# A change to a kernel

A Trainium2 kernel in raw Bass. Each change is traced through the code before it is run; then its result is given, and at the end why.

## The inputs

From the reference program:

~~~python
kernel_name = 'mk_lm_tower_d1_tok_ids1024_r4_c0cdb6'
~~~

The reference program's inputs, by name, type and shape:

~~~text
x: int32 [4, 1024]
L0_tok_coeff_weight: float32 [50257, 4]
L0_tok_base_embed_weight: float32 [4, 256]
L0_tok_lang_bias: float32 [4, 256]
L0_attn_Wv: float32 [256, 256]
L0_attn_bv: float32 [256]
L0_attn_Wo: float32 [256, 256]
L0_attn_bo: float32 [256]
L0_ffn_moe_router: float32 [256, 8]
L0_ffn_moe_w13: float32 [8, 256, 1024]
L0_ffn_moe_w2: float32 [8, 512, 256]
~~~

## The kernel

This version passes the check below. Parts that the changes do not touch are left out, as marked.

~~~python
import math
from contextlib import ExitStack
import concourse.bass as bass
from concourse import mybir
F32 = mybir.dt.float32
BF16 = mybir.dt.bfloat16
F16 = mybir.dt.float16
I32 = mybir.dt.int32
U32 = mybir.dt.uint32
ALU = mybir.AluOpType
ACT = mybir.ActivationFunctionType
X = mybir.AxisListType.X
ds = bass.ds
P = 128
NBATCH, S, D = 4, 1024, 256
T = NBATCH * S
NT = T // P
KT = S // P
H = 16
DK = D // H
NB = 4
NA = NB + 1
E, FF = 8, 512
PART = 32
NSPLIT = 6
HG = H // 4
XR0 = 64
XC0 = XR0 + NA
XROWS = XC0 + NB
QROWS = XROWS + NA * NA
# ... lines 31 to 33 left out
ETILES = 2 * T // P + E
# ... lines 35 to 38 left out
DE = D + E
SLOTS = T // P
# ... lines 41 to 43 left out
WIDE, BUFS, RING = 3, 2, 4
EARLY = 3
GROUPS = NBATCH * HG
GITEMS = 4 * 2 * KT
GQUADS = GITEMS // 4
ITEMS = GROUPS * GITEMS
# ... lines 50 to 56 left out
class Carve:
    def __init__(self, room):
        self.room, self.at = room, 0
    def __call__(self, name, shape, dt=F32):
# ... lines 61 to 63 left out
        view = self.room[0:shape[0], self.at:self.at + words]
        self.at += -(-words // 8) * 8
        assert self.at <= self.room.shape[1], (name, self.at, self.room.shape)
# ... lines 67 to 76 left out
        self.eng, self.sem, self.n = eng, sem, 0
# ... lines 78 to 81 left out
def attention(g, ins, out, sem, tmp, early, late, initial):
    PS, w13, w2 = g.PS, ins["w13"], ins["w2"]
    wo_s = g.shared[:, EARLY * 4 * D + RING * WIDE * 512:].rearrange("p (c d) -> p c d", c=2)
    base_s, lb_s, cst_s = early("base_s", [NB, D]), early("lb_s", [NB, D]), early("cst_s", [NB, D])
    bt, bc, msum = g.bt_ext[:, 0:D], early("bc", [NB, D]), early("msum", [NB, 2])
    wvT_s, bc_bc = early("wvT_s", [P, 2, D]), early("bc_bc", [P, 2, NB, NB])
    m5T, bv_s = early("m5T", [P, 2, NA]), early("bv_s", [P, 2])
    rep, kmov, m5_rows = early("rep", [P, 2, PART]), early("kmov", [P, 2, H, PART]), early("m5_rows", [P, 2, PART])
# ... lines 90 to 96 stand in the diff
    tmax, csum, tvar, tseed = late("tmax", [P, KT]), late("csum", [P, KT]), late("tvar", [P, KT]), late("tseed", [P, KT], I32)
    trstd, tt = late("trstd", [P, KT]), late("tt", [P, KT])
    kq = late("kq", [QROWS, H])
    z_c, xa = xtok[:, :, XC0:XROWS], xtok[:, :, XR0:XC0]
# ... lines 101 to 107 stand in the diff
    ak_mm, ak_copied, xq_copied = sem("ak_mm"), sem("ak_copied"), sem("xq_copied")
    own_mm, own_read, krb_ready = sem("own_mm"), sem("own_read"), sem("krb_ready")
    consts_ready, heads_in = sem("consts_ready"), sem("heads_in")
# ... lines 111 to 114 left out
    assert tmp.at >= XBUF * XW
    qf = tmp("qf", [P, 2, S], BF16)
    bo_wide, m_blk = tmp("bo_wide", [P, 2, H]), tmp("m_blk", [P, 2, 2, 2, NJ, NB])
# ... lines 118 to 121 left out
    z, z_blk = tmp("z", [P, 2, 4, NJ // 2, NB]), tmp("z_blk", [P, 2, 2, P])
    h1s, xn, rows = tmp("h1s", [P, 2, 2, DE]), tmp("xn", [P, 2, D]), tmp("rows", [P, 2, 2, XW], I32)
# ... lines 124 to 145 left out
    tmp.at = max(tmp.at, EXPERTS_ROOM)
# ... lines 147 to 149 left out
    u_mm, u_read, u_step, qf_ready = sem("u_mm"), sem("u_read"), sem("u_step"), sem("qf_ready")
# ... lines 151 to 156 left out
    rank_mm, rank_read, pos_ready = sem("rank_mm"), sem("rank_read"), sem("pos_ready")
# ... lines 158 to 163 left out
    blk_ready, pair_mm, pair_copied = sem("blk_ready"), sem("pair_mm"), sem("pair_copied")
# ... lines 165 to 172 left out
    pieces = []
    for e in range(E):
        for c in range(2):
# ... lines 176 to 181 stand in the diff
        piece = w_raw[:, n % WB, :]
        return piece if n < W13 else piece.rearrange("p (c d) -> p c d", c=4)
    def pieces_of(grp):
        return range(BESIDE * grp // GROUPS, BESIDE * (grp + 1) // GROUPS)
# ... lines 186 to 192 stand in the diff
    def tile_of(grp, kk):
        return KT * (grp // HG) + 2 * (grp % HG) + kk
    def sync(sp):
        out_rows = out[0:T].rearrange("(t p) d -> p t d", p=P)
# ... lines 197 to 209 left out
        def weights_and_keys():
# ... lines 211 to 213 left out
            for n in range(NB):
# ... lines 215 to 220 left out
            sp.dma_start(g.woT_s[:, :, 0:D], ins["woT"].rearrange("(c p) e -> p c e", p=P)).then_inc(later_in, 16)
            sp.dma_start(wo_s, ins["wo"].rearrange("(c p) d -> p c d", p=P)).then_inc(wo_in, 16)
            sp.wait_ge(kr_ready, 2)
# ... lines 224 to 231 stand in the diff
            sp.wait_ge(heads_ready, 1)
            for b in range(1, NBATCH):
                sp.dma_start(g.xT[0:XR0, S * b:S * b + S], g.xT[0:XR0, 0:S]).then_inc(heads_in, 16)
        if initial:
            weights_and_keys()
        for grp in range(GROUPS):
            for n in pieces_of(grp):
                load(n)
            if grp == 0:
                if initial:
# ... lines 242 to 250 left out
            load(n)
        store_x(GROUPS - 2)
        store_h(GROUPS - 1)
# ... lines 254 to 260 stand in the diff
    def tensor(pe):
        def query_product(grp, half):
            n, b, hg = 2 * grp + half, grp // HG, grp % HG
            if n >= 1:
                pe.wait_ge(u_read, n)
            if initial and half == 0 and grp == 1:
                pe.wait_ge(pair_copied, KT // 2)
            if initial and half == 0 and hg == 0:
# ... lines 269 to 272 left out
            pe.matmul(PS[:, UB, :], g.krb[:, b % 2, P * hg:P * hg + P],
                      g.xq[:, S * b + 512 * half:S * b + 512 * half + 512], start=True, stop=True).then_inc(u_mm, 1)
        def scores(u):
            if u >= BUFS:
# ... lines 277 to 283 stand in the diff
                r, k0 = slice(32 * slot, 32 * slot + 32), S * (grp // HG) + P * kt
                last = pe.matmul(PS[:, WIDE * (u % BUFS) + i, :], g.ak[r, k0:k0 + P],
                                 qf[r, grp % 2, 512 * c:512 * c + 512], start=True, stop=True)
            last.then_inc(scores_ready, 1)
        def sums(quad):
# ... lines 289 to 291 left out
            if initial and quad % (HG * GQUADS) == 0:
                pe.wait_ge(va_ready, grp // HG + 1)
            pe.wait_ge(exp_done, (4 * quad + 3) // WIDE + 1)
            for slot in range(4):
                last = pe.matmul(PS[32 * slot:32 * slot + 32, ACC, :], g.va[:, KT * (grp // HG) + kt, c, :],
                                 prob[:, (4 * quad + slot) % (RING * WIDE), :],
                                 start=kt == 0 and c == 0, stop=kt == KT - 1 and c == 1)
            last.then_inc(summed, 1)
        def fold(grp):
            pe.wait_ge(acc_copied, grp + 1)
            pe.wait_ge(u_read, min(2 * grp + 4, 2 * GROUPS))
            if grp >= 1:
# ... lines 304 to 310 stand in the diff
            batch = preparing(grp, 2)
            if batch is not None:
# ... lines 313 to 323 left out
        def tile_rows(grp, kk):
            t = tile_of(grp, kk)
            if initial and grp == 0:
# ... lines 327 to 329 left out
            if initial and grp == HG:
# ... lines 331 to 335 left out
            pe.matmul(PS[:, UB, 0:DE], g.xT[0:XROWS, P * t:P * t + P], g.resid[:], start=True, stop=False)
            pe.matmul(PS[:, UB, 0:DE], z_blk[:, grp % 2, kk, :], g.pair[:, t % KT, :], start=False, stop=True).then_inc(h_mm, 1)
        def last_residuals():
            for kk in range(2):
                t = tile_of(LAST, kk)
                pe.matmul(PS[:, kk, 0:DE], g.xT[0:XROWS, P * t:P * t + P], g.resid[:], start=True, stop=False)
        def last_rows():
            pe.wait_ge(z_placed, LAST + 1)
            for kk in range(2):
                t = tile_of(LAST, kk)
                pe.matmul(PS[:, kk, 0:DE], z_blk[:, LAST % 2, kk, :], g.pair[:, t % KT, :], start=False, stop=True).then_inc(h_mm, 1)
# ... lines 347 to 352 left out
        def rank(grp):
            pe.wait_ge(chosen_ready, grp + 1)
            pe.wait_ge(u_read, min(2 * grp + 6, 2 * GROUPS))
            batch = preparing(grp + 1, 1)
            if batch is not None:
                pe.wait_ge(xT_copied, 2 * batch + 1)
            batch = preparing(grp + 1, 2)
            if batch is not None:
# ... lines 361 to 366 stand in the diff
        def pair_product(k):
# ... lines 368 to 375 stand in the diff
            last.then_inc(pair_mm, 1)
        def router_mean():
            pe.wait_ge(later_in, 64)
            pe.wait_ge(u_read, 2)
# ... lines 380 to 382 left out
        def router_products():
# ... lines 384 to 389 left out
            for k in range(2):
                last = pe.matmul(PS[0:NB, UB, 48:48 + E], g.bcT[:, k, :], rc[:, k, :], start=k == 0, stop=k == 1)
            last.then_inc(router_mm, 1)
        def bias_rows():
            pe.wait_ge(router_copied, 4)
            for c in range(2):
                pe.matmul(PS[0:H, UB, 64:64 + DE], g.m_rep[:, :, NB], g.woT_s[:, c, :], start=c == 0, stop=False)
            pe.matmul(PS[0:H, UB, 64:64 + D], g.ones[0:1, 0:H], g.bo_s[:], start=False, stop=False)
            for c in range(2):
                last = pe.matmul(PS[0:H, UB, 64 + D:64 + DE], bo_wide[:, c, :], rc[:, c, :], start=False, stop=c == 1)
# ... lines 400 to 405 left out
        def turn_keys(batch, bank):
            pe.wait_ge(ak_ready, batch + 1)
            for t in range(KT):
# ... lines 409 to 411 left out
        def own_scores(batch, bank):
            pe.wait_ge(xT_copied, 2 * batch + 2)
            for c in range(2):
                last = pe.matmul(PS[PART * c:PART * c + H, bank, :], kq[XR0:QROWS, :],
                                 g.xT[XR0:QROWS, S * batch + 512 * c:S * batch + 512 * c + 512], start=True, stop=True)
            last.then_inc(own_mm, 1)
        def weights_and_keys():
            pe.wait_ge(dve_out, BC)
            for c in range(2):
                last = pe.transpose(PS[:, 0, NB * c:NB * c + NB], bc[:, P * c:P * c + P], g.ident[0:NB, 0:NB])
            last.then_inc(pe_step, 1)
            pe.wait_ge(dve_out, BCT)
            pe.wait_ge(wv_in, 16)
            for c in range(2):
                for k in range(2):
                    last = pe.matmul(PS[:, 1, NB * c:NB * c + NB], wvT_s[:, k, P * c:P * c + P], g.bcT[:, k, :],
                                     start=k == 0, stop=k == 1)
            last.then_inc(pe_step, 1)
            pe.wait_ge(dve_out, PROD)
            for k in range(2):
                last = pe.matmul(PS[:, 3, 0:NB * NB], g.ones[:], bc_bc[:, k].rearrange("p m n -> p (m n)"),
                                 start=k == 0, stop=k == 1)
            last.then_inc(pe_step, 1)
            pe.wait_ge(dve_out, KMOV)
            for k in range(2):
                last = pe.matmul(PS[XR0:XC0, 4, :], m5T[:, k, :], kmov[:, k].rearrange("p h r -> p (h r)"),
                                 start=k == 0, stop=k == 1)
            last.then_inc(pe_step, 1)
            for k in range(2):
                last = pe.matmul(PS[0:PART, 6, :], m5_rows[:, k, :], kmov[:, k].rearrange("p h r -> p (h r)"),
                                 start=k == 0, stop=k == 1)
            last.then_inc(pe_step, 1)
            pe.wait_ge(dve_out, MMASK)
            for k in range(2):
                last = pe.matmul(PS[:, 5, 0:H * NA], mod_sel[:], mmask[:, k].rearrange("p h n -> p (h n)"),
                                 start=k == 0, stop=k == 1)
            last.then_inc(pe_step, 1)
# ... lines 449 to 451 left out
        def after(quad):
            grp, at = quad // GQUADS, quad % GQUADS
            if initial and grp == 0:
                if at == 0:
                    router_mean()
                if at == 1:
                    router_products()
                if at == 3:
                    bias_rows()
# ... lines 461 to 468 stand in the diff
                if at == f:
                    fold(grp - 1)
                if at == f + 1:
                    turn(grp - 1)
                if at in (f + 3, second):
                    tile_rows(grp - 1, int(at == second))
            if at in (f + 7, f + 9) and 1 <= grp < GROUPS - 1:
                query_product(grp + 1, int(at == f + 9))
            if at in (8, 10) and grp == 0:
                query_product(1, int(at == 10))
            ready = max(12, f + 10)
            if at == ready and preparing(grp, 1):
                pe.wait_ge(u_read, 2 * grp + 4)
                turn_tokens(preparing(grp, 1), 0, UB)
            if at == ready and preparing(grp, 2):
                pe.wait_ge(u_read, 2 * grp + 4)
                turn_keys(preparing(grp, 2), UB)
            if at == ready and initial and grp == GROUPS - HG:
                pe.wait_ge(u_read, 2 * grp + 4)
                worst_own()
            if at == (10 if grp == LAST else 14) and grp >= 1:
                rank(grp - 1)
            if at == 15 and preparing(grp, 1):
                pe.wait_ge(rank_read, grp)
                turn_tokens(preparing(grp, 1), 1, UB)
            if at == 15 and preparing(grp, 2):
                pe.wait_ge(rank_read, grp)
                own_scores(preparing(grp, 2), UB)
        def first_gap(grp):
            return next(at for at in (1, 2, 3) if gap_follows(GQUADS * grp + at))
        def gap_follows(quad):
            return quad % 3 == 2
        if initial:
# ... lines 502 to 505 left out
            pe.wait_ge(kq_in, 16 * NA)
            pe.wait_ge(kr_copied, 1)
# ... lines 508 to 542 left out
    def gpsimd(pool):
# ... lines 544 to 554 left out
        def gather(batch):
            for t in range(KT * batch, KT * batch + KT):
                pool.indirect_dma_start(g.cw[:, t, :], None, ins["coeff"],
                                        bass.IndirectOffsetOnAxis(g.xi[:, t:t + 1].bitcast(U32), 0)).then_inc(gathered[batch], 16)
        def values(batch):
            pool.wait_ge(xtok_ready, batch + 1)
            for c in range(2):
                last = pool.tensor_copy(g.va[:, KT * batch:KT * batch + KT, c, 8 * c:8 * c + NA], xa)
            last.then_inc(va_ready, 1)
        def constants():
            step = Chain(pool, pool_step)
            own_head = g.xT[0:H, 0:S]
            step(pool.memset(g.xT[0:XR0, 0:S], 0.0))
# ... lines 568 to 580 left out
            step(pool.iota(g.iota_i[:, 0:ECOLS], [[0, ECOLS // 2], [2 * P, 2]], 2 * T, 2))
            step(pool.tensor_copy(g.spare_row[:], g.iota_i[:, 0:ECOLS]))
            step(pool.iota(g.pair_no[:], [[2 * P, NT], [1, 2]], 0, 2))
            step(pool.memset(g.blank[:], 4 * T))
            pool.sem_inc(consts_ready, 1)
        if initial:
# ... lines 587 to 595 left out
            gather(3)
            constants()
        pool.memset(z_blk[:], 0.0).then_inc(blk_zeroed, 1)
# ... lines 599 to 605 stand in the diff
            if initial and grp == GROUPS - HG:
                pool.wait_ge(krb_ready, NBATCH)
            for n in pieces_of(grp):
# ... lines 609 to 629 left out
    def scalar(act):
        token_units = {(GITEMS * HG * (batch - 1) + 4 * 12) // WIDE: batch for batch in range(1, NBATCH)} if initial else {}
        gap_units = {(GITEMS * (grp + 2) + 4 * 9) // WIDE: grp for grp in range(GROUPS - 2)}
# ... lines 633 to 635 left out
        def high(n):
            act.wait_ge(w_in[n % WB], 16 * (n // WB + 1))
            act.copy(pieces[n][1], raw(n)).then_inc(w_hi, 1)
        def exponents(batch):
            act.wait_ge(submax, batch + 1)
            act.activation(g.cw[:, KT * batch:KT * batch + KT], g.cw[:, KT * batch:KT * batch + KT], ACT.Exp).then_inc(exped, 1)
        def first_tokens():
# ... lines 643 to 648 stand in the diff
            act.wait_ge(ak_mm, 1)
            act.wait_ge(xq_set, 1)
            act.copy(g.xq[0:32, 0:S].rearrange("p (j r) -> p j r", j=NJ),
                     PS[0:32, 2, :].bitcast(BF16).rearrange("p (r j) -> p j r", j=NJ)).then_inc(xq_copied, 1)
            act.copy(g.ak[:, 0:S], PS[:, 2, :].bitcast(BF16)).then_inc(ak_copied, 1)
        if initial:
            first_tokens()
        for u in range(UNITS):
# ... lines 657 to 659 left out
            n, buf, at = len(unit_items(u)), WIDE * (u % BUFS), WIDE * (u % RING)
            act.activation(prob[:, at:at + n, :].rearrange("p n q -> p (n q)"),
# ... lines 662 to 676 left out
        act.copy(rows_h[:, LAST % 2, :, 0:D], xn[:]).then_inc(halved, 1)
# ... lines 678 to 681 left out
    def vector(dve):
        link = Chain(dve, dve_step)
        def query_features(grp, half):
# ... lines 685 to 688 left out
            dve.scalar_tensor_tensor(ures[:], u1[:], g.part_c[:, 0:1], PS[:, UB, :], ALU.mult, ALU.add).then_inc(u_read, 1)
            dve.wait_ge(u_read, n + 1)
            dve.tensor_copy(u2[:], ures[:]).then_inc(u_step, 1)
            dve.wait_ge(u_step, 2 * n + 2)
            if half == 0 and grp >= 2:
                dve.wait_ge(scores_ready, (GITEMS * (grp - 1) - 1) // WIDE + 1)
            dve.scalar_tensor_tensor(qf[:, grp % 2, 512 * half:512 * half + 512], u2[:], g.part_c[:, 1:2], ures[:],
                                     ALU.mult, ALU.add).then_inc(qf_ready, 1)
            dve.wait_ge(qf_ready, n + 1)
        def fold_out(grp):
            dve.wait_ge(folded, grp + 1)
            sums = PS[:, UB, 0:256].rearrange("p (i s r) -> p i s r", i=4, s=8)
            dve.reciprocal(rden[:], sums[:, :, :, NB]).then_inc(rden_step, 1)
            dve.wait_ge(rden_step, grp + 1)
            for c in range(2):
                sums = PS[:, UB, 0:256].rearrange("p (i c s r) -> p c s i r", i=4, c=2, s=4)
                last = dve.tensor_tensor(z[:, grp % 2, :, 4 * c:4 * c + 4, :], sums[:, c, :, :, 0:NB],
                                         rden[:].rearrange("p i (c s) -> p c s i", c=2)[:, c].unsqueeze(3).to_broadcast([P, 4, 4, NB]),
# ... lines 707 to 716 left out
        def copy_rows(grp, kk):
# ... lines 718 to 720 left out
            dve.tensor_copy(h1s[:, grp % 2, kk, :], PS[:, kk if grp == LAST else UB, 0:DE]).then_inc(h_copied, 1)
        def choose(grp):
# ... lines 723 to 733 left out
            dve.tensor_tensor(chosen[:], picked[:, 0:2, :], picked[:, 2:4, :], ALU.add).then_inc(chosen_ready, 1)
# ... lines 735 to 783 left out
        def weigh(grp):
# ... lines 785 to 788 left out
            dve.scalar_tensor_tensor(w[:, :, 1], gap[:, grp % 2, 1, :], -1.0, w[:, :, 0], ALU.add, ALU.mult).then_inc(rows_ready, 1)
        def rank_read_out(grp):
# ... lines 791 to 794 left out
            dve.tensor_tensor(place[:].rearrange("p t e -> p (t e)"), PS[:, UB, TRI:TRI + 2 * E],
                              now.rearrange("p t e -> p (t e)"), ALU.add).then_inc(rank_read, 1)
# ... lines 797 to 810 left out
        def tiles_out():
# ... lines 812 to 828 left out
            dve.tensor_tensor(row[:], over[:], g.row_no[:], ALU.add).then_inc(row_ready, 1)
# ... lines 830 to 853 left out
        def tokens_shifted(batch):
            cw = g.cw[:, KT * batch:KT * batch + KT]
            dve.wait_ge(gathered[batch], 16 * KT)
            link(dve.tensor_reduce(tmax[:], cw, X, ALU.max))
            dve.tensor_tensor(cw, cw, tmax[:].unsqueeze(2).to_broadcast([P, KT, NB]), ALU.subtract).then_inc(submax, 1)
# ... lines 859 to 870 left out
        def tokens_normal(batch):
# ... lines 872 to 882 left out
            dve.tensor_tensor(xtok[:, :, XROWS:QROWS].rearrange("p t (n m) -> p t n m", n=NA),
                              xa.unsqueeze(3).to_broadcast([P, KT, NA, NA]),
                              xa.unsqueeze(2).to_broadcast([P, KT, NA, NA]), ALU.mult).then_inc(xtok_ready, 1)
        def tokens_split(batch):
# ... lines 887 to 895 left out
            dve.tensor_copy(ak_rep[:], ak_one[:].unsqueeze(2).to_broadcast([P, KT, 4, PART])).then_inc(ak_ready, 1)
        def tokens_out(batch, half):
            dve.wait_ge(xT_mm, 2 * batch + half + 1)
            dve.tensor_copy(g.xT[XR0:QROWS, S * batch + 512 * half:S * batch + 512 * half + 512],
                            PS[XR0:QROWS, UB, :]).then_inc(xT_copied, 1)
# ... lines 901 to 910 left out
        def shift_rows(batch):
# ... lines 912 to 914 left out
            dve.tensor_scalar(g.krb[PART:PART + H, batch % 2, :], g.pat[:], shift_p[:, batch:batch + 1], None, ALU.mult).then_inc(krb_ready, 1)
        def worst_ready():
            dve.tensor_reduce(all_own[:], own[:, 2, :].unsqueeze(1), X, ALU.max).then_inc(all_ready, 1)
        def flag_out():
# ... lines 919 to 921 left out
            dve.tensor_scalar(g.flag[:], worst[:, 1:2], -1.0, 1.0, ALU.mult, ALU.add).then_inc(flag_set, 1)
        def weights_and_keys():
            def give(instruction):
                instruction.then_inc(dve_out, 1)
            dve.memset(g.krb[:], 0.0)
            dve.memset(g.ones[:], 1.0)
            dve.memset(xtok[:, :, 0:XR0], 0.0)
# ... lines 929 to 936 left out
            link(dve.tensor_tensor(base_s[:], base_s[:], lb_s[:], ALU.add))
            link(dve.tensor_scalar(cst_s[:], cst_s[:], 0.1, None, ALU.mult))
            link(dve.scalar_tensor_tensor(bt, base_s[:], float(D) ** 0.5, cst_s[:], ALU.mult, ALU.add))
            link(dve.reduce_sum(msum[:, 0:1], bt, X))
            link(dve.tensor_scalar(msum[:, 1:2], msum[:, 0:1], -1.0 / D, None, ALU.mult))
            give(dve.tensor_scalar(bc[:], bt, msum[:, 1:2], None, ALU.add))
            dve.memset(kq[XR0:QROWS, :], 0.0).then_inc(kr_ready, 1)
            dve.memset(rep[:], 0.0)
            dve.memset(m5_rows[:], 0.0)
            dve.wait_ge(pe_step, 1)
            give(dve.tensor_copy(g.bcT[:], PS[:, 0, 0:2 * NB].rearrange("p (c n) -> p c n", c=2)))
            dve.wait_ge(dve_out, BCT)
            give(dve.tensor_tensor(bc_bc[:], g.bcT[:].unsqueeze(3).to_broadcast([P, 2, NB, NB]),
                                   g.bcT[:].unsqueeze(2).to_broadcast([P, 2, NB, NB]), ALU.mult))
            dve.memset(g.xq[:].bitcast(U32), ONE_PAIR).then_inc(xq_set, 1)
            dve.wait_ge(pe_step, 2)
            dve.tensor_copy(m5T[:, :, NB:NA], bv_s[:].unsqueeze(2))
            give(dve.tensor_copy(m5T[:, :, 0:NB], PS[:, 1, 0:2 * NB].rearrange("p (c n) -> p c n", c=2)))
            dve.wait_ge(dve_out, M5T)
            link(dve.tensor_scalar(rep[:, :, 0:NSPLIT * NA].rearrange("p c (s n) -> p c s n", n=NA),
                                   m5T[:].unsqueeze(2).to_broadcast([P, 2, NSPLIT, NA]), 1.0 / DK ** 0.5, None, ALU.mult))
            dve.tensor_copy(m5_rows[:, :, 0:NSPLIT * NA].rearrange("p c (s n) -> p c s n", n=NA),
                            m5T[:].unsqueeze(2).to_broadcast([P, 2, NSPLIT, NA]))
            for c in range(2):
                last = dve.tensor_tensor(kmov[:, c], rep[:, c].unsqueeze(1).to_broadcast([P, H, PART]),
                                         head_mask[:, c].unsqueeze(2).to_broadcast([P, H, PART]), ALU.mult)
            give(last)
            for c in range(2):
                dve.tensor_tensor(mmask[:, c], m5T[:, c].unsqueeze(1).to_broadcast([P, H, NA]),
                                  head_mask[:, c].unsqueeze(2).to_broadcast([P, H, NA]), ALU.mult)
            link(dve.tensor_scalar(mod_i[:], mod_i[:], DK - 1, None, ALU.bitwise_and))
            give(dve.tensor_scalar(mod_sel[:], mod_i[:], 0.0, None, ALU.is_equal))
            dve.wait_ge(pe_step, 3)
            link(dve.tensor_scalar(g.vb[:], PS[:, 3, 0:NB * NB], 1.0 / D, None, ALU.mult))
            dve.memset(ak_one[:, :, NSPLIT * NA:PART], 0.0)
            dve.wait_ge(const_ready, 3)
            dve.tensor_copy(g.row_no[:], g.iota_p[:])
            link(dve.tensor_scalar(g.iota_p[:], g.iota_p[:], PART - 1, None, ALU.bitwise_and))
            link(dve.tensor_copy(g.part_r[:], g.iota_p[:]))
            for col, lowest in ((0, 3 * NA), (1, 5 * NA)):
                dve.tensor_scalar(g.part_c[:, col:col + 1], g.part_r[:], float(lowest), -1.0, ALU.is_ge, ALU.mult)
            dve.memset(g.pat[:], 0.0).then_inc(dve_step, 1)
            link.n += 1
            dve.wait_ge(dve_step, link.n)
            ones_at = g.pat[:].rearrange("p (h r) -> p h r", h=H)[:, :, 0:NSPLIT * NA]
            ones_at = ones_at.rearrange("p h (s n) -> p h s n", n=NA)[:, :, :, NB]
            dve.tensor_copy(ones_at, g.ident[0:H, 0:H].unsqueeze(2).to_broadcast([H, H, NSPLIT]))
# ... lines 984 to 1001 stand in the diff
            dve.wait_ge(pe_step, 6)
            dve.tensor_copy(g.m_rep[:].rearrange("p h n -> p (h n)"), PS[:, 5, 0:H * NA])
        def pair_blocks(k):
            for c in range(2):
                last = dve.tensor_tensor(m_blk[:, k % 2, c], g.m_rep[:, 2 * k:2 * k + 2, 0:NB].unsqueeze(2).to_broadcast([P, 2, NJ, NB]),
                                         g.j_mask[:, c].unsqueeze(1).unsqueeze(3).to_broadcast([P, 2, NJ, NB]), ALU.mult)
            last.then_inc(blk_ready, 1)
        def pair_out(k):
            dve.wait_ge(pair_mm, k + 1)
            dve.tensor_copy(g.pair[:, k, :], PS[:, UB, 0:DE]).then_inc(pair_copied, 1)
        def router_out():
            dve.wait_ge(later_in, 64)
            dve.wait_ge(router_mm, 1)
            dve.scalar_tensor_tensor(rc[:], PS[:, UB, 0:E].unsqueeze(1).to_broadcast([P, 2, E]), -1.0 / D, g.rt_s[:],
                                     ALU.mult, ALU.add).then_inc(router_copied, 1)
            dve.wait_ge(router_mm, 2)
            dve.tensor_copy(g.bt_ext[:, D:DE], PS[0:NB, UB, 48:48 + E]).then_inc(router_copied, 1)
            dve.tensor_copy(g.woT_s[:, :, D:DE], PS[:, UB, 16:16 + 2 * E].rearrange("p (c e) -> p c e", c=2)).then_inc(router_copied, 1)
            dve.tensor_copy(bo_wide[:], g.bo_col[:].unsqueeze(2).to_broadcast([P, 2, H])).then_inc(router_copied, 1)
            dve.wait_ge(router_mm, 3)
            dve.tensor_copy(g.resid[0:H, :], PS[0:H, UB, 64:64 + DE]).then_inc(router_copied, 1)
        def pairs_first():
            pair_blocks(0)
            pair_blocks(1)
            router_out()
# ... lines 1027 to 1037 stand in the diff
        query_features(0, 1)
        if initial:
            dve.scalar_tensor_tensor(g.krb[0:PART, 1, :], k2[:], g.part_c[0:PART, 1:2], kres[:], ALU.mult, ALU.add)
            dve.memset(g.resid[:], 0.0)
            pairs_first()
        for grp in range(GROUPS):
            if preparing(grp - 1, 1):
# ... lines 1045 to 1050 stand in the diff
                link(dve.tensor_copy(run[:, 0, 0, :], g.expert_base[:]))
            if grp >= 2:
                normalise(grp - 2)
# ... lines 1054 to 1075 left out
            if initial and grp == GROUPS - HG:
# ... lines 1077 to 1079 left out
            if grp + 1 < GROUPS:
                query_features(grp + 1, 0)
            if grp >= 1:
# ... lines 1083 to 1090 stand in the diff
                rank_read_out(grp - 1)
                places_out(grp - 1)
                normalise(grp - 1)
# ... lines 1094 to 1100 left out
            if initial and grp == GROUPS - HG:
# ... lines 1102 to 1105 left out
            dve.tensor_scalar(acc_s[:], PS[:, ACC, :], TINY, None, ALU.add).then_inc(acc_copied, 1)
# ... lines 1107 to 1125 left out
    return sync, gpsimd, lows_left, vector, scalar, tensor
def row_maxima(g, sem, tmp):
    PS = g.PS
# ... lines 1129 to 1136 stand in the diff
    def sync(sp):
# ... lines 1138 to 1146 stand in the diff
        dve.memset(xTr[:], 0.0).then_inc(zeroed, 1)
        dve.memset(u_s[:], 0.0).then_inc(zeroed, 1)
        dve.wait_ge(zeroed, 2)
        with dve.Fori(0, NBATCH) as b:
            with dve.Fori(0, KT) as q:
                t = b * KT + q
                dve.wait_ge(u_mm, t + FREE)
                dve.tensor_copy(xtile[XR0:XC0, 0, :], g.xT[XR0:XC0, ds(t * P, P)]).then_inc(tile_in, 1)
# ... lines 1155 to 1166 left out
        link = Chain(dve, taken)
        for n in range(2):
            for k in range(3):
                dve.tensor_copy(g.krb[32 * k + 32:32 * k + 32 + H, n, :], g.pat[:])
        for n in range(8):
            dve.wait_ge(turned, n + 1)
            shift = PS[0:H, n, :]
            spread = g.xq[:, S * (n // 2):S * (n // 2) + S].rearrange("p (j r) -> p r j", j=NJ)[:, 32 * (n % 2):32 * (n % 2) + 32, :]
# ... lines 1175 to 1179 left out
            dve.tensor_copy(spread[64:64 + H], part[:, 1].rearrange("p (r j) -> p r j", j=NJ))
            link(dve.tensor_copy(spread[96:96 + H], rest[:, 1].rearrange("p (r j) -> p r j", j=NJ)))
    def tensor(pe):
# ... lines 1183 to 1196 stand in the diff
                for h in range(H):
                    m = 2 + 2 * (h % 2)
                    pe.wait_ge(maxed, t * H + max(h - 1, 0) + FREE)
# ... lines 1200 to 1209 left out
def experts(g, out, sem, tmp, lows_left):
    PS = g.PS
# ... lines 1212 to 1223 left out
    assert tmp.at <= EXPERTS_ROOM
# ... lines 1225 to 1259 left out
    def gpsimd(pool):
        def gather(j):
            pool.indirect_dma_start(xs_w[:, j % XBUF, :], None, g.xrows,
                                    bass.IndirectOffsetOnAxis(g.idx_tok[:, j:j + 1].bitcast(U32), 0),
                                    bounds_check=T - 1, oob_is_err=False).then_inc(xs_in[j % XBUF], 16)
# ... lines 1265 to 1269 left out
        def scatter(m, apart):
# ... lines 1271 to 1276 left out
            pool.indirect_dma_start(out, bass.IndirectOffsetOnAxis(g.idx_tok[:, m:m + 1].bitcast(U32), 0),
                                    y_s[:, m % XBUF, :], None, bounds_check=T + 2 * P - 1, oob_is_err=True,
                                    compute_op=ALU.add).then_inc(y_out[m % 2], 16)
# ... lines 1280 to 1347 left out
    def scalar(act):
# ... lines 1349 to 1352 left out
        def copy_y(k, j):
            act.wait_ge(y_mm, j + 1)
            act.wait_ge(y_free, j + 2)
            act.copy(y_s[:, k, :], PS[:, YB[k % 2], 0:D]).then_inc(y_copied, 1)
# ... lines 1357 to 1359 left out
        def body(i, last):
            for k in range(XBUF):
# ... lines 1362 to 1365 left out
                elif k == 0:
                    act.wait_ge(hid_turned, 1)
                    act.copy(hidT[:, XBUF - 1, 0:4, :], PS[:, HTB, :].rearrange("p (c r) -> p c r", c=4)).then_inc(hi_ready, 1)
        steps(act, body)
    def vector(dve):
        def hidden(k, j, round_):
            pair = xs_w[:, k, D:XW].bitcast(F32)
            dve.wait_ge(xT_in[k], 16 * round_ + 16)
            dve.tensor_scalar(weight[:, k % 2:k % 2 + 1], g.second[:, ds(j, 1) if not isinstance(j, int) else slice(j, j + 1)],
                              pair[:, 1:2], pair[:, 0:1], ALU.mult, ALU.add).then_inc(weighed, 1)
# ... lines 1376 to 1396 left out
def tower(nc, ins, out):
    with ExitStack() as whole:
        def held(name, shape, dt=F32):
            return whole.enter_context(nc.sbuf_tensor(name, shape, dt))
        made = {}
        def sem(name):
            if name not in made:
                made[name] = whole.enter_context(nc.semaphore(name))
            return made[name]
# ... lines 1406 to 1412 stand in the diff
        g.identb = held("identb", [P, P], BF16)
        g.fold_sel = held("fold_sel", [P, 64])
        g.tri_b, g.ones_b = held("tri_b", [P, P], BF16), held("ones_b", [P, P], BF16)
        g.ones = held("ones", [P, P])
        g.iota_i, g.iota_r = held("iota_i", [P, P], I32), held("iota_r", [P, P])
        g.spare_row, g.blank = held("spare_row", [P, ECOLS]), held("blank", [P, P], I32)
        g.pair_no, g.expert_base = held("pair_no", [P, NT, 2], I32), held("expert_base", [P, E])
        g.iota_p = held("iota_p", [P, 1], I32)
        g.part_r, g.part_c, g.row_no = held("part_r", [P, 1]), held("part_c", [P, 2]), held("row_no", [P, 1])
        g.flag, g.more, g.warm = held("flag", [1, 1], I32), held("more", [1, 1], I32), held("warm", [1, 1])
        g.idx_tok, g.second = held("idx_tok", [P, ECOLS], I32), held("second", [P, ECOLS])
        g.tile_expert = held("tile_expert", [1, ECOLS + 1], I32)
        g.iota_e = g.iota_r[:, 0:E]
        g.shared = held("shared", [P, EARLY * 4 * D + RING * WIDE * 512 + 2 * D])
# ... lines 1427 to 1436 stand in the diff
        w13_room = held("w13_p", [P, E, 4 * FF])
        g.w13_p = w13_room[:].rearrange("p e f -> p (e f)").bitcast(BF16).rearrange("p (e w c f) -> p w c e f", e=E, w=2, c=2)
        g.w2_p = g.shared[:, 0:E * 4 * D].bitcast(BF16).rearrange("p (e w c d) -> p w c e d", w=2, c=4, e=E)
        room = held("room", [P, ROOM])
        met = sem("met")
        early = w13_room[:, 0:E - 1].rearrange("p e f -> p (e f)")
# ... lines 1443 to 1451 left out
        sp_a, pool_a, lows_a, dve_a, act_a, pe_a = attention(g, ins, out, sem, Carve(room[:]), Carve(early), Carve(late), True)
# ... lines 1453 to 1455 left out
        sp_b, pool_b, lows_b, dve_b, act_b, pe_b = attention(g, ins, out, sem_again, Carve(room[:]), Carve(early), Carve(late), False)
# ... lines 1457 to 1487 left out
def kernel(**inputs):
# ... lines 1489 to 1494 left out
    arrays = {
        "x_t": np.ascontiguousarray(given["x"].reshape(NT, P).T),
# ... lines 1497 to 1499 left out
        "wvT": np.ascontiguousarray(given["L0_attn_Wv"].T),
        "bv_col": np.ascontiguousarray(bv.reshape(2, P).T),
        "woT": np.ascontiguousarray(given["L0_attn_Wo"].T),
# ... lines 1503 to 1516 left out
~~~

## The check

Each version is built for the chip and then run in the instruction-level simulator with its race detector on. The run must end, and the outputs must be finite and agree with the reference within bounds. A version can fail by a data race, a semaphore race, a deadlock, NaN or inf, wrong values, a read of memory that it has not written, or a refusal by the build. The simulator fills memory that was never written with NaN and refuses most reads of bytes that still belong to an earlier tile.

## Change 1, to the kernel above

~~~diff
--- before.py
+++ after.py
@@ -90,7 +90,7 @@
     k1, k2, kres = early("k1", [PART, H * PART], BF16), early("k2", [PART, H * PART], BF16), early("kres", [PART, H * PART])
     head_i, head_mask, mmask = early("head_i", [P, 2, H], I32), early("head_mask", [P, 2, H]), early("mmask", [P, 2, H, NA])
     mod_i, mod_sel, tri_f = early("mod_i", [P, P], I32), early("mod_sel", [P, P]), early("tri_f", [P, P])
-    kn, kr = early("kn", [XC0, NA, H]), early("kr", [XC0, H * PART])
+    kn = early("kn", [XC0, NA, H])
     xtok = late("xtok", [P, KT, QROWS])
     ak_one, ak_rep = late("ak_one", [P, KT, PART], BF16), late("ak_rep", [P, KT, 4, PART], BF16)
     quad, a_res = late("quad", [P, KT, NB, NB]), late("a_res", [P, 2, KT, NA])
@@ -101,7 +101,8 @@
     pool_step = sem("a_pool_step")
     x_in, small_in, wv_in, later_in = sem("x_in"), sem("small_in"), sem("wv_in"), sem("later_in")
     const_ready, gathered = sem("const_ready"), [sem(f"gathered{b}") for b in range(NBATCH)]
-    kr_ready, kq_in, kr_copied, kr_saved = sem("kr_ready"), sem("kq_in"), sem("kr_copied"), sem("kr_saved")
+    kr_ready, kq_in, kr_copied, k_halved = sem("kr_ready"), sem("kq_in"), sem("kr_copied"), sem("k_halved")
+    kres_ready = sem("kres_ready")
     dve_out, pe_step, va_zeroed, xq_set = sem("w_dve_out"), sem("w_pe_step"), sem("va_zeroed"), sem("xq_set")
     submax, exped, xtok_ready, va_ready = sem("submax"), sem("exped"), sem("xtok_ready"), sem("va_ready")
     ak_ready, xT_mm, xT_copied = sem("ak_ready"), sem("xT_mm"), sem("xT_copied")
@@ -176,6 +177,7 @@
             pieces.append((w13[e, P * c:P * c + P, :], g.w13_p[:, 0, c, e, :], g.w13_p[:, 1, c, e, :]))
     for e in range(E):
         pieces.append((w2[e].rearrange("(c p) d -> p c d", p=P), g.w2_p[:, 0, :, e, :], g.w2_p[:, 1, :, e, :]))
+    PAIRS = {(1, 0): 4, (2, 1): 5, (3, 12): 6, (3, 13): 7}
     W13 = 2 * E
     BESIDE = W13 + EARLY
     def raw(n):
@@ -186,7 +188,7 @@
     def unit_items(u):
         return range(WIDE * u, min(WIDE * u + WIDE, ITEMS))
     def place_of(item):
-        return item // GITEMS, item % GITEMS // 8, item % 8 // 4, item % 4
+        return item // GITEMS, item % (GITEMS // 2) // 4, item % GITEMS // (GITEMS // 2), item % 4
     def preparing(grp, step):
         batch = grp // HG + 1
         return batch if initial and grp % HG == step and batch < NBATCH else None
@@ -224,8 +226,6 @@
             for n in range(NA):
                 sp.dma_start(kq[XROWS + NA * n:XROWS + NA * n + NA, :],
                              kn[XR0:XC0, n, :]).then_inc(kq_in, 16)
-            sp.wait_ge(kr_copied, 1)
-            sp.dma_start(g.kr_rows, kr[XR0:XC0, :]).then_inc(kr_saved, 16)
             sp.wait_ge(router_copied, 3)
             sp.dma_start(g.resid[XC0:XROWS, :], g.bt_ext[:]).then_inc(ex_in, 16)
         def heads_of_batches():
@@ -254,7 +254,6 @@
         store_x(GROUPS - 1)
         if initial:
             sp.wait_ge(heads_in, 16 * (NBATCH - 1))
-            sp.wait_ge(kr_saved, 16)
         for k in range(2):
             sp.wait_ge(h_stored[k], 16 * (GROUPS // 2))
             sp.wait_ge(x_stored[k], 16 * (GROUPS // 2))
@@ -277,7 +276,7 @@
                 pe.wait_ge(exp_done, u - BUFS + 1)
             for i, item in enumerate(unit_items(u)):
                 grp, kt, c, slot = place_of(item)
-                if item % GITEMS in (0, 4):
+                if item % (GITEMS // 2) == 0:
                     pe.wait_ge(qf_ready, 2 * grp + 1 + c)
                 if initial and item % (HG * GITEMS) == 0:
                     pe.wait_ge(ak_copied, grp // HG + 1)
@@ -304,7 +303,8 @@
                 pe.wait_ge(rank_read, grp)
             if initial and grp == 0:
                 pe.wait_ge(consts_ready, 1)
-                pe.wait_ge(pair_copied, KT)
+            if initial and grp in (0, 1):
+                pe.wait_ge(pair_copied, 5 + grp)
             batch = preparing(grp, 1)
             if batch is not None:
                 pe.wait_ge(xT_copied, 2 * batch + 2)
@@ -361,6 +361,8 @@
                 pe.wait_ge(xq_copied, batch + 1)
             if initial and grp + 1 == GROUPS - HG:
                 pe.wait_ge(flag_set, 1)
+            if initial and grp == 2:
+                pe.wait_ge(pair_copied, KT)
             pick = chosen[:].rearrange("p t e -> p (t e)")
             pe.matmul(PS[:, UB, TRI:TRI + 2 * E], g.tri_b[:], pick, start=True, stop=True)
             pe.matmul(PS[:, UB, TOT:TOT + 2 * E], g.ones_b[:], pick, start=True, stop=True).then_inc(rank_mm, 1)
@@ -368,8 +370,12 @@
             pe.wait_ge(blk_ready, k + 1)
             if k >= 1:
                 pe.wait_ge(pair_copied, k)
-            if k == KT // 2:
+            if k == 4:
                 pe.wait_ge(u_read, 4)
+            if k == 5:
+                pe.wait_ge(xT_copied, 4)
+            if k == 6:
+                pe.wait_ge(u_read, 10)
             for c in range(2):
                 last = pe.matmul(PS[:, UB, 0:DE], m_blk[:, k % 2, c].rearrange("p h j n -> p (h j n)"),
                                  g.woT_s[:, c, :], start=c == 0, stop=c == 1)
@@ -461,8 +467,8 @@
                     pe.wait_ge(router_copied, 5)
                 if at in (4, 5, 6, 7):
                     pair_product(at - 4)
-                if at in (11, 12, 13, 14):
-                    pair_product(at - 7)
+            if initial and (grp, at) in PAIRS:
+                pair_product(PAIRS[grp, at])
             f = first_gap(grp)
             second = f + 4 if grp == LAST else f + 6
             if grp >= 1:
@@ -599,7 +605,6 @@
         pool.wait_ge(blank_in, 16 * (TROWS // P))
         if initial:
             pool.wait_ge(qf_ready, 1)
-            pool.wait_ge(kr_saved, 16)
         for grp in range(GROUPS):
             if preparing(grp, 2) is not None:
                 values(preparing(grp, 2))
@@ -643,6 +648,13 @@
             act.wait_ge(dve_out, BC)
             act.activation(g.warm[0:1, 0:1], g.ident[0:1, 0:1], ACT.Exp)
             exponents(0)
+            act.wait_ge(pe_step, 4)
+            act.copy(kn[XR0:XC0], PS[XR0:XC0, 4, :].rearrange("p (h r) -> p r h", h=H)[:, 0:NA]).then_inc(kr_ready, 1)
+            act.copy(g.kr, PS[XR0:XC0, 4, :]).then_inc(kr_copied, 1)
+            act.wait_ge(pe_step, 5)
+            act.copy(k1[:], PS[0:PART, 6, :]).then_inc(k_halved, 1)
+            act.wait_ge(kres_ready, 1)
+            act.copy(k2[:], kres[:]).then_inc(k_halved, 1)
             for half in range(2):
                 act.wait_ge(xT_mm, half + 1)
                 act.copy(g.xT[XR0:QROWS, 512 * half:512 * half + 512], PS[XR0:QROWS, half, :]).then_inc(xT_copied, 1)
@@ -984,18 +996,14 @@
             for c in range(2):
                 dve.tensor_copy(g.j_mask[:, c].rearrange("p (q j) -> p q j", q=2),
                                 head_mask[:, c].rearrange("p (j q) -> p q j", q=2))
-            dve.wait_ge(pe_step, 4)
-            dve.tensor_copy(kn[XR0:XC0], PS[XR0:XC0, 4, :].rearrange("p (h r) -> p r h", h=H)[:, 0:NA]).then_inc(kr_ready, 1)
             tokens_shifted(0)
-            dve.tensor_copy(kr[XR0:XC0, :], PS[XR0:XC0, 4, :]).then_inc(kr_copied, 1)
             tokens_varied(0)
             tokens_normal(0)
+            dve.wait_ge(k_halved, 1)
+            dve.scalar_tensor_tensor(kres[:], k1[:], g.part_c[0:PART, 0:1], PS[0:PART, 6, :], ALU.mult, ALU.add).then_inc(kres_ready, 1)
             tokens_split(0)
-            dve.wait_ge(pe_step, 5)
-            k_rows = PS[0:PART, 6, :]
-            link(dve.tensor_copy(k1[:], k_rows))
-            link(dve.scalar_tensor_tensor(kres[:], k1[:], g.part_c[0:PART, 0:1], k_rows, ALU.mult, ALU.add))
-            link(dve.tensor_copy(k2[:], kres[:]))
+            dve.wait_ge(kres_ready, 1)
+            dve.wait_ge(k_halved, 2)
             dve.scalar_tensor_tensor(g.krb[0:PART, 0, :], k2[:], g.part_c[0:PART, 1:2], kres[:], ALU.mult, ALU.add)
             own_top(0, 4)
             shift_rows(0)
@@ -1027,11 +1035,10 @@
             for k in range(KT // 2):
                 pair_out(k)
                 pair_blocks(k + 2)
-        def pairs_last():
-            for k in range(KT // 2, KT):
-                pair_out(k)
-                if k + 2 < KT:
-                    pair_blocks(k + 2)
+        def pair_after(k):
+            pair_out(k)
+            if k + 2 < KT:
+                pair_blocks(k + 2)
         if initial:
             weights_and_keys()
         query_features(0, 0)
@@ -1045,6 +1052,8 @@
                 tokens_out(preparing(grp - 1, 1), 1)
             if preparing(grp - 1, 2):
                 own_top(preparing(grp - 1, 2), UB)
+            if initial and grp in (1, 2):
+                pair_after(3 + grp)
             if grp == (1 if initial else 0):
                 if initial:
                     dve.wait_ge(consts_ready, 1)
@@ -1083,8 +1092,9 @@
                 choose(grp - 1)
             if grp + 1 < GROUPS:
                 query_features(grp + 1, 1)
-            if initial and grp == 0:
-                pairs_last()
+            if initial and grp == 3:
+                pair_after(6)
+                pair_after(7)
             if grp >= 2:
                 weigh(grp - 2)
             if grp == LAST:
@@ -1129,8 +1139,6 @@
     xTr, xtile = tmp("xTr", [P, T]), tmp("xtile", [XROWS, 2, P])
     part, rest = tmp("rm_part", [H, 2, 512], BF16), tmp("rm_rest", [H, 2, 512])
     u_s, rmax = tmp("u_s", [P, HG, 4, P]), tmp("rmax", [P, NT, H])
-    kr = tmp("rm_kr", [XC0, H * PART])
-    kr_back = sem("rm_kr_back")
     zeroed, replicated, u_mm, u_copied = sem("rm_zeroed"), sem("rm_replicated"), sem("rm_u_mm"), sem("rm_u_copied")
     tile_in, scored, maxed, negated = sem("rm_tile_in"), sem("rm_scored"), sem("rm_maxed"), sem("rm_negated")
     turned, taken = sem("rm_turned"), sem("rm_taken")
@@ -1138,9 +1146,7 @@
         sp.wait_ge(zeroed, 2)
         for k in range(4):
             sp.dma_start(xTr[32 * k:32 * k + NA, :], g.xT[XR0:XC0, 0:T]).then_inc(replicated, 16)
-        sp.dma_start(kr[XR0:XC0, :], g.kr_rows).then_inc(kr_back, 16)
         sp.wait_ge(replicated, 64)
-        sp.wait_ge(kr_back, 16)
     def vector(dve):
         dve.sem_inc(u_copied, FREE)
         dve.sem_inc(maxed, FREE)
@@ -1183,14 +1189,13 @@
         pe.sem_inc(u_mm, FREE)
         pe.sem_inc(scored, FREE)
         pe.wait_ge(replicated, 64)
-        pe.wait_ge(kr_back, 16)
         with pe.Fori(0, NBATCH) as b:
             with pe.Fori(0, KT) as q:
                 t = b * KT + q
                 pe.wait_ge(tile_in, t + 1)
                 pe.wait_ge(u_copied, t + FREE)
                 for k in range(HG):
-                    last = pe.matmul(PS[:, 0, P * k:P * k + P], kr[XR0:XC0, P * k:P * k + P], xtile[XR0:XC0, 0, :],
+                    last = pe.matmul(PS[:, 0, P * k:P * k + P], g.kr[:, P * k:P * k + P], xtile[XR0:XC0, 0, :],
                                      start=True, stop=True)
                 last.then_inc(u_mm, 1)
                 pe.wait_ge(u_copied, t + 1 + FREE)
@@ -1406,7 +1411,6 @@
         g = Parts()
         g.PS = whole.enter_context(nc.psum_tensor("PS", [P, 8, 512], F32))
         g.xrows = nc.dram_tensor("xrows", (T, XW), I32, kind="Internal").ap()
-        g.kr_rows = nc.dram_tensor("kr_rows", (NA, H * PART), F32, kind="Internal").ap()
         g.slots = nc.dram_tensor("slots", (TROWS * P, 1), I32, kind="Internal").ap()
         g.table = g.slots.rearrange("(a b) o -> a (b o)", b=P)
         g.ident = held("ident", [P, P])
@@ -1427,10 +1431,12 @@
         g.ring = g.shared[:, EARLY * 4 * D:EARLY * 4 * D + RING * WIDE * 512]
         g.pair, g.resid = held("pair", [P, KT, DE]), held("resid", [XROWS, DE])
         g.xT = held("xT", [QROWS, T])
-        g.woT_s, g.bt_ext, g.bcT = held("woT_s", [P, 2, DE]), held("bt_ext", [NB, DE]), held("bcT", [P, 2, NB])
+        few = held("few", [P, H * PART // 2 + DE])
+        g.kr = few[XR0:XC0, 0:H * PART]
+        g.woT_s, g.bt_ext, g.bcT = held("woT_s", [P, 2, DE]), few[0:NB, H * PART // 2:], held("bcT", [P, 2, NB])
         g.rt_s, g.bo_col, g.bo_s = held("rt_s", [P, 2, E]), held("bo_col_s", [P, 2]), held("bo_s", [1, D])
         g.m_rep, g.j_mask = held("m_rep", [P, H, NA]), held("j_mask", [P, 2, NJ])
-        g.krb, g.pat, g.xq = held("krb", [P, 2, H * PART], BF16), held("pat", [H, H * PART], BF16), held("xq", [P, T], BF16)
+        g.krb, g.pat, g.xq = held("krb", [P, 2, H * PART], BF16), few[0:H, 0:H * PART // 2].bitcast(BF16), held("xq", [P, T], BF16)
         g.ak = held("ak", [P, T], BF16)
         g.va = held("va", [P, NT, 2, PART])
         g.xi, g.cw, g.vb = held("xi", [P, NT], I32), held("cw", [P, NT, NB]), held("vb", [P, NB * NB])
~~~

### Trace

1. Hunks, in order.
   - `kr` leaves the early carve.
   - `kr_saved` is replaced by `k_halved` and `kres_ready`.
   - `PAIRS` places pair products 4 to 7.
   - `place_of` runs all kt for c=0, then all kt for c=1.
   - SP loses the `kr_rows` store and its final wait.
   - The `qf_ready` test in `scores` changes.
   - `fold` and `rank` get new `pair_copied` waits.
   - `pair_product` gets new waits, and its calls in `after` move.
   - Pool loses its `kr_saved` wait.
   - ACT takes the `kn`, `g.kr`, `k1` and `k2` copies from banks 4 and 6.
   - DVE loses them, and `pairs_last` becomes `pair_after` in groups 1, 2 and 3.
   - `row_maxima` reads `g.kr` directly.
   - `few` holds `g.kr`, `bt_ext` and `pat`.

2. `few`: does any view overlap another? XR0=64 and XC0=69.
   - `g.kr` is rows 64-68, words 0-511.
   - `g.pat` is rows 0-15, words 0-255, which is 512 bf16.
   - `g.bt_ext` is rows 0-3, words 256-519, which is 264 = DE.
   - All are disjoint. The size is 520*4 = 2080 bytes, against 1056 + 1024 = 2080 before. No space is added.

3. Item order: GITEMS=64, so kt = item%32//4 and c = item%64//32.
   - Item 0 gives (0,0), item 28 gives kt 7, c 0, item 32 gives kt 0, c 1, and item 60 gives kt 7, c 1.
   - Each (kt,c) pair occurs once per slot.
   - The `start` condition holds only on the group's first quad and `stop` only on its last, so the accumulation is intact.
   - `item % 32 == 0` waits for 2*grp+1 at c=0 and for 2*grp+2 at c=1, which is the right half each time.
   - `quad` unpacking inside `sums` is in left-out lines; the printed use of kt and c fits the order.

4. Can `qf` be overwritten while the new order still reads it? `query_features(grp, 0)` waits for scores through item 64*(grp-1)-1, so all of group grp-2, the same slot, has finished. Half 1 follows on DVE's queue. No reader remains.

5. Start-up handshake. ACT runs `exponents(0)`, which waits for `submax` 1. DVE reaches `tokens_shifted(0)` without any wait on ACT's new copies.
   - ACT then waits for `pe_step` 4, which PE posts after `KMOV`, already given by DVE. It copies `kn` and `g.kr`, waits for 5, copies `k1`, and sets `k_halved`=1.
   - DVE waits for 1 and writes `kres`, giving `kres_ready`=1.
   - ACT copies `k2`, giving `k_halved`=2. DVE waits for 2 before writing `krb`.
   - Neither side waits for something behind its own wait. `xT_mm` comes after this on ACT, and DVE's krb path does not feed the ACT copies. The cycle question closes.

6. Bank 6 and bank 4. ACT's read of bank 6 completes before DVE's read of it, through `k_halved` 1.
   - The remaining PE matmul of `pe_step` 6 goes to bank 5, so it shares no bank with these reads.
   - For bank 4, PE holds `pe.wait_ge(kr_copied, 1)`. The `g.kr` copy carries it and follows the `kn` copy on ACT's strict FIFO. PE also waits for `kq_in` 80, which follows the read of `kn`.
   - A later writer of bank 6 follows DVE's `kres`, which now precedes `ak_ready` and `krb_ready`. The exact waits are left out, but the read has moved earlier, not later, on DVE.

7. `kr_ready` now has two incrementers, DVE's `kq` memset and ACT's `kn` copy. SP waits for 2 and the total is 2, so both are required and neither can substitute. `k_halved` has only ACT and `kres_ready` only DVE.

8. Is a same-engine read left without a wait? The `kres` read of `k1` has `k_halved` 1. The `krb` read of `kres` has `kres_ready` and that of `k2` has `k_halved` 2. The later `krb[.., 1, :]` write reads the same finished data. `part_c` was written before several chained waits, including `link.n`. The Trainium skill's Vector engine page warns that DRAIN does not cover a same-engine read; semaphores do here.

9. Early-room reuse. Pool and SP dropped `kr_saved`, which protected only the removed `kr`. `kn` is still read by SP's DMA. `qf_ready` 1 follows the own-score path, and PE waits for `kq_in` before that, so `kn` is finished before the weights overwrite it.

10. Pair 4 at (1,0): `blk_ready` 5 comes from `pairs_first`, which builds blocks 0 to 5.
   - Bank UB was last used by `query_product(1,1)` at (0,10), and u_read 4 closes that.
   - DVE does `pair_after(4)` at the start of group 1, and `fold(0)` at at=1 (quad 17%3=2) waits for `pair_copied` 5.
   - DVE waits for `pair_mm` 5, while `pair_product(4)` itself waits only for `blk_ready` 5, `pair_copied` 4 and u_read 4, all of which DVE posts before group 1. No cycle.

11. Pair 5 at (2,1): UB's last user is `turn_tokens(1,1)` at (1,15).
   - `xT_copied` is 2 from ACT, then 3 and 4 from DVE. The wait for 4 matches `tokens_out(1,1)`, which DVE executes directly before `pair_after(5)`.
   - `blk_ready` 6 is available. f=3 in group 2 (quad 35), and `fold(1)` waits for 6.
   - Tiles 4 and 5 are read in group 3, so the pairs they need are copied in time.

12. Pairs 6 and 7 at (3,12) and (3,13): group 3 has f=2, so the queries for group 4 are at 9 and 11.
   - They give n=8 and 9, and u_read 10 covers both.
   - DVE runs `query_features(4,1)` and then `pair_after(6)`, `pair_after(7)`. Blocks 6 and 7 were made by `pair_after(4)` and `pair_after(5)`, with counts 7 and 8.
   - Slot 0 was freed by `pair_mm` 5 and slot 1 by `pair_mm` 6.
   - Pair 7 waits for `pair_copied` 7. `rank(2)` at 14 waits for 8.
   - `choose(2)` precedes these on DVE and `rank_read_out(2)` comes later. `tile_rows(3)`, reading tiles 6 and 7, runs in group 4.

13. While DVE waits for `pair_mm` 7, can PE stall before quad 12? Its sums and scores depend on ACT. ACT's group-3 gap work is at quad 9 and concerns group 1, whose `normalise` DVE issued at the group's start. No cycle shows; parts of ACT's loop are left out.

14. `row_maxima`: lhsT `g.kr` and the moving `xtile[XR0:XC0]` both start at partition 64 with 5 rows and are fp32. PE already waited for `kr_copied` in the first pass, and nobody rewrites those rows.

15. Weighing: no printed line leaves an unordered access, a short count or a cycle. The riskiest new access is pair 5 overwriting UB after the token transpose, closed by `pe.wait_ge(xT_copied, 4)`. Next comes bank 4 reuse after ACT's copies, closed by `kr_copied`. Residual doubt lies in left-out lines for scratch aliasing of `m_blk`, whose life is now longer. The forecast is a pass.

Verdict before the run: it passes the check (chance of passing: 86 in 100).

### Result

The version passed the check. It also gave the right result on a Trainium2 chip.

## Why change 1 passed

A near version failed with a data race:

~~~text
PsumBankConflict: PSUM bank conflict (core 0): DVE READ(PS) and the earlier PE WRITE(PS) both use PSUM bank 7, partitions 0-31, and nothing orders them: the earlier instruction is PE instruction #638 and engine DVE is only synchronized with PE instructions through #626.
Prior Instruction I-13071 :  PE Matmult out=[dt.float32@PS_set+3888:[[4096, 128], [1, 16]]] in=[dt.bfloat16@room_set+13264:[[22000, 128], [1, 16]], dt.bfloat16@ones_b_set:[[128, 128], [1, 128]]] start_tensor_calc=True stop_tensor_calc=True tile_size=(128, 128) tile_position=(0, 0)  update:S[rank_mm]++1
[cut]
~~~

From that version to this one:

~~~diff
--- before.py
+++ after.py
@@ -306,6 +306,4 @@
             if initial and grp in (0, 1):
                 pe.wait_ge(pair_copied, 5 + grp)
-            if initial and grp == 3:
-                pe.wait_ge(pair_copied, KT)
             batch = preparing(grp, 1)
             if batch is not None:
@@ -364,4 +362,6 @@
             if initial and grp + 1 == GROUPS - HG:
                 pe.wait_ge(flag_set, 1)
+            if initial and grp == 2:
+                pe.wait_ge(pair_copied, KT)
             pick = chosen[:].rearrange("p t e -> p (t e)")
             pe.matmul(PS[:, UB, TRI:TRI + 2 * E], g.tri_b[:], pick, start=True, stop=True)
~~~

Pair products 6 and 7 share bank 7 (`UB`) with the rank products. In group 3, DVE runs `choose(2)`, then `query_features(4, 1)`, then `pair_after(6)` and `pair_after(7)`. `rank(2)` comes on PE at quad 14, right after `pair_product(7)` at quad 13. Its older waits are `chosen_ready` 3 and `u_read` 10, and DVE posts both before it copies pair 7. The added `pe.wait_ge(pair_copied, KT)` under `grp == 2` is the only printed line that holds PE until that copy has left the bank.

The near version had this wait in `fold` under `grp == 3`. `fold(3)` runs in group 4, after `rank(2)`. The message shows the result: a PE matmul with `ones_b`, updating `rank_mm`, writes bank 7, and a DVE read of that bank is synchronized only through PE #626, not #638. The message does not name the DVE instruction; it is likely the `pair_copied` copy of pair 7.

The rule comes from the message and from the Trainium skill's PSUM page: accesses by two engines to one bank and quadrant must be ordered, whatever the columns. Dropping the late wait is safe, since `fold(3)` waits for `rank_read` 3, which DVE posts after `pair_after(7)`.

The trace in hindsight. The forecast was right. Step 12 decided it: it placed `rank(2)` at quad 14, put `choose(2)` before the pair copies on DVE, and cited the wait for `pair_copied` 8. No step's conclusion is false, but two clauses are loose: step 1 lists `k2` among the copies from banks 4 and 6, though it is copied from `kres`, and step 5 says that the krb path does not feed the ACT copies, though `kres` feeds the `k2` copy through `kres_ready`, as the same step traces. Step 15 ranked pair 5 and bank 4 as the riskiest places; the near run points to `rank(2)` instead. Steps 3, 6, 13 and 15 rested partly on left-out lines: the unpacking in `sums`, later writers of bank 6, ACT's loop and the placing of `m_blk`. The simulator pass settles the checker's side of these; the correct chip run shows no wrong result there.

To carry over. When work that uses a shared PSUM bank moves to a later slot, find the very next writer of that bank in issue order and check that it waits for the last reader; the same wait in a later consumer is too late.
